# A change to a kernel

A Trainium2 kernel in raw Bass. Each change is traced through the code before it is run; then its result is given, and at the end why.

## The inputs

The reference program's inputs, by name, type and shape:

~~~text
L0_attn_x: float32 [8, 512, 128]
L0_attn_w_qkv: float32 [128, 384]
L0_attn_w_out: float32 [128, 128]
L0_attn_b_out: float32 [128]
L0_ffn_w_gate: float32 [352, 128]
L0_ffn_w_up: float32 [352, 128]
L0_ffn_w_down: float32 [128, 352]
L1_attn_Wq: float32 [128, 128]
L1_attn_bq: float32 [128]
L1_attn_Wk: float32 [128, 128]
L1_attn_bk: float32 [128]
L1_attn_Wv: float32 [128, 128]
L1_attn_bv: float32 [128]
L1_attn_Wo: float32 [128, 128]
L1_attn_bo: float32 [128]
L1_ffn_Wr1: float32 [128, 32]
L1_ffn_br1: float32 [32]
L1_ffn_Wr2: float32 [32, 8]
L1_ffn_br2: float32 [8]
L1_ffn_Ws1: float32 [128, 512]
L1_ffn_bs1: float32 [512]
L1_ffn_Ws2: float32 [512, 128]
L1_ffn_bs2: float32 [128]
L1_ffn_We1: float32 [8, 128, 512]
L1_ffn_be1: float32 [8, 512]
L1_ffn_We2: float32 [8, 512, 128]
L1_ffn_be2: float32 [8, 128]
~~~

## The kernel

This version passes the check below. Parts that the changes do not touch are left out, as marked.

~~~python
import concourse.bass as bass
from concourse import mybir
from concourse.alu_op_type import AluOpType as ALU
from contextlib import ExitStack
FP32 = mybir.dt.float32
BF16 = mybir.dt.bfloat16
I32 = mybir.dt.int32
U32 = mybir.dt.uint32
ACT = mybir.ActivationFunctionType
AX = mybir.AxisListType
P = 128
B, T = 8, 512
# ... lines 13 to 22 left out
E, FE = 8, 512
# ... lines 24 to 30 left out
TS = 256
# ... lines 32 to 35 left out
TILE_SLOTS = (9, 11, 13, 15)
AHEAD = len(TILE_SLOTS)
FIRST_UNITS, FIRST_NEXT = 12, 6
FIRST_SHIFT = 3
NTILE = 2 * B * T // TS + E - 1
NFULL = -(-(2 * (B - 1) * T - E * (TS - 1)) // TS)
WROW = FE + EC * P + EC + P
NW, NX, NRES = 4, 4, 4
LAST = B - 1
# ... lines 45 to 68 left out
def two_layers(nc, x, w_qkv, w_out0, b_out0, w_gate, w_up, w_down, wqT, wkT, wvT, woT, bq, bk, bv, bo,
               wr1, br1, wr2, br2, w1s, b1s, w2s, b2s, wmoe, scratch, rest, xsort, y2, base, out):
    ctx = ExitStack()
    with ctx:
# ... lines 73 to 92 left out
        iota_t, token = sb("iota_t", [P, NTILE]), sb("token", [P, NT])
        minus_half, table_out = sb("minus_half", [P, NT]), sb("table_out", [P, 8 * B + 2 * AHEAD])
# ... lines 95 to 143 left out
        t_exp, t_row = sb("t_exp", [P, NTILE]), sb("t_row", [P, NTILE])
        w_row, x_row = sb("w_row", [P, NTILE], I32), sb("x_row", [P, NTILE], I32)
# ... lines 146 to 148 left out
        aside = sb("aside", [P, NTILE, 2])
        y_row = sb("y_row", [P, NTILE, 2], I32)
        spare = [qs[0][:, :, :].rearrange("p h t -> p (h t)").bitcast(FP32), ks[0][:, :, :].rearrange("p h t -> p (h t)").bitcast(FP32)]
        wbuf = [spare[i // 2][:, i % 2 * WROW:(i % 2 + 1) * WROW] for i in range(NW)]
        xg = [spare[i // 2][:, 2 * WROW + i % 2 * 2 * XW:2 * WROW + (i % 2 + 1) * 2 * XW].rearrange("p (h c) -> p h c", c=XW) for i in range(NX)]
# ... lines 154 to 158 left out
        over_tiles = [spare[i][:, behind_x + 4 * P:behind_x + 4 * P + NTILE * E].rearrange("p (i e) -> p i e", e=E)
                      for i in range(2)]
        after, used = over_tiles
# ... lines 162 to 196 left out
        w_in = [sem(f"w_in{i}") for i in range(NW)]
        xg_in = [sem(f"xg_in{i}") for i in range(NX)]
# ... lines 199 to 241 left out
        def _(pe):
# ... lines 243 to 371 left out
            def router_hidden(b):
                product(("r1", b), wr1_sb[:, :], xnT[1][:, :], rows=32)
            def router_logits(b):
                ring_read(pe, ("r1", b))
                token_product(("lg", b), r1_sb, wr2_sb[:, :], width=E)
# ... lines 377 to 393 left out
                bank = to_ring(("o", b))
                for t in range(NT):
                    for c in range(EC):
                        done = pe.matmul(bank[:, t * P:(t + 1) * P], hs[:, c, t * P:(t + 1) * P], w2_sb[:, c, :],
                                         start=c == 0, stop=c == EC - 1)
                done.then_inc(ring_full, 1)
            def tile_in(i):
                pe.wait_ge(xg_in[i % NX], (i // NX + 1) * 16)
                bank = to_ring(("T", i))
                for h in range(2):
                    done = pe.transpose(bank[:, h * P:(h + 1) * P], xg[i % NX][:, h, 0:P], ident[:, :])
                done.then_inc(ring_full, 1)
            def tile_hidden(i):
                pe.wait_ge(w_in[i % NW], (i // NW + 1) * 16)
                ring_read(pe, ("T", i))
                bank, full = to_pair(("TH", i))
                for c in range(EC):
                    done = pe.matmul(bank[:, c // 2, c % 2 * TS:(c % 2 + 1) * TS], wbuf[i % NW][:, c * P:(c + 1) * P], xgT[i % 2],
                                     start=True, stop=True)
                done.then_inc(full, 1)
            def tile_out(i):
                pair_read(pe, ("TH", i))
                bank, full = to_pair(("TO", i))
                for h in range(2):
                    for c in range(EC):
                        done = pe.matmul(bank[:, 0, h * P:(h + 1) * P], hm[i % 2][:, c, h * P:(h + 1) * P],
                                         wbuf[i % NW][:, FE + c * P:FE + (c + 1) * P], start=c == 0, stop=c == EC - 1)
                done.then_inc(full, 1)
            def work_a(b, k, place):
                at = (k, place)
                if b <= LAST:
                    if at == ((0, "d") if b else (SLOTS - FIRST_UNITS, "a")):
                        max_rows(0, b, 1)
                    if at == (11, "a"):
                        ffn_hidden(b, 0)
                    if at == (12, "a"):
                        ffn_hidden(b, 1)
                    if at == (13, "a"):
                        ffn_hidden(b, 2)
                    if at == (14, "a"):
                        ffn_down(b)
                if 1 <= b < LAST:
                    if at == (0, "a"):
                        norm0(b + 1)
                    if at == (4 if b > 1 else 5, "d"):
                        q0(b + 1)
                    if at == (6 if b > 1 else 7, "d"):
                        k0(b + 1)
                if b >= 2:
                    if at == (4, "a"):
                        sums_transposed(1, b - 2, 0)
                    if at == (5, "a"):
                        sums_transposed(1, b - 2, 2)
                    if at == (6, "a"):
                        attention_transposed(1, b - 2)
                    if at == (7, "a"):
                        attention_out(1, b - 2)
                if b >= 1:
                    if at == (1, "d"):
                        v1(b - 1)
# ... lines 454 to 462 stand in the diff
                    if at == (15, "a"):
                        shared_out(b - 1)
            def work_b(b, k, place):
                at = (k, place)
                if b >= 1 and at == (0, "d"):
                    max_rows(1, b - 1, 1)
                if at == (2, "a"):
                    sums_transposed(0, b, 0)
                if at == (3, "a"):
                    sums_transposed(0, b, 2)
                if at == (4, "a"):
                    attention_transposed(0, b)
                if at == (5, "a"):
                    attention_out(0, b)
                if at == (8, "a"):
                    norm1(b)
                if at == (10 if b < LAST else 9, "a"):
                    q1(b)
                if at == ((10, "d") if b < LAST else (10, "a")):
                    k1(b)
                if b + 1 <= LAST:
                    if at == (1, "d"):
                        quantized_x(b + 1)
                    if at == (3, "d"):
                        v0(b + 1)
                    if at == (6, "b"):
                        gate_pair(b + 1, 0)
                    if at == (7, "b"):
                        gate_pair(b + 1, 1)
                    if at == (8, "b"):
                        up_pair(b + 1, 0)
                    if at == (11, "b"):
                        up_pair(b + 1, 1)
                    if at == (9, "a"):
                        max_rows(0, b + 1, 0)
                    if at == (12, "a"):
                        router_hidden(b)
                    if at == (13, "a"):
                        router_logits(b)
                else:
                    if at == (8, "b"):
                        router_hidden(b)
                    if at == (9, "b"):
                        router_logits(b)
                    if at == (11, "a"):
                        ranks(b)
            def turn_a(b):
                for k in range(SLOTS):
                    if b <= LAST:
                        score_pair(0, b, k, 0)
                    else:
                        flush_sums()
                    work_a(b, k, "a")
                    if b <= LAST:
                        score_pair(0, b, k, 1)
                    work_a(b, k, "b")
                    for unit in units_a(b, k):
                        for i in range(2):
                            maxima(*unit, i)
                    work_a(b, k, "d")
                    flush_sums()
                    if b <= LAST:
                        pending.append((slot_of(0, b, k), 0, b, k))
                    else:
                        tile_step(AHEAD + k)
            def turn_b(b):
                for k in range(SLOTS):
                    if b >= 1:
                        score_pair(1, b - 1, k, 0)
                    else:
                        flush_sums()
                    work_b(b, k, "a")
                    if b >= 1:
                        score_pair(1, b - 1, k, 1)
                    work_b(b, k, "b")
                    for unit in units_b(b, k):
                        for i in range(2):
                            maxima(*unit, i)
                    work_b(b, k, "d")
                    flush_sums()
                    if b >= 1:
# ... lines 544 to 546 left out
            def tile_step(i):
                if i == 0:
                    tile_in(0)
                if i + 1 < NTILE:
                    tile_in(i + 1)
                if i < NTILE:
# ... lines 553 to 603 left out
            for k in range(SLOTS, NTILE + 1 - AHEAD):
# ... lines 605 to 609 left out
                tile_step(AHEAD + k)
# ... lines 611 to 622 left out
        def _(act):
# ... lines 624 to 670 left out
                    wait(act, pv_done, s - NEX + 1)
                bank, free = from_pair(("E", l, b, k, i))
                act.activation(ex[:, s % NEX, 2 * i:2 * i + 2, :], bank[:, :, :], ACT.Exp, scale=SCALE).then_inc(free, 1)
            def sums_out(l, b, n):
                act.wait_ge(pv_done, slot_of(l, b, 8 * n + 8))
                act.copy(pv_sb[:, n, :], acc[:, :]).then_inc(acc_free, 1)
            def max_rows(l, b, half):
                layer, batches = rows_before(l, b)
                wait(act, rows_in[layer][half], batches * N_ROWS)
                bank = from_ring(("m", l, b, half))
                act.copy(nm_hl[:, half, 0, :], bank[0:NH // 2, :]).then_inc(high_ready, 1)
            def router_hidden(b):
                bank = from_ring(("r1", b))
                act.activation(r1_sb[:, :], bank[0:32, :], ACT.Relu, bias=br1_sb[:, 0:1]).then_inc(ring_free, 1)
            def router_exp(b):
                act.wait_ge(lgd_ready, b + 1)
                act.activation(le[:, :, :], le[:, :, :], ACT.Exp).then_inc(le_ready, 1)
            def router_tanh(b):
                act.wait_ge(gd_ready, b + 1)
                act.activation(e2[:, :], e2[:, :], ACT.Tanh, scale=0.25).then_inc(e2_ready, 1)
            def tile_hidden(i):
                bank, free = from_pair(("TH", i))
                for c in range(EC):
                    done = act.activation(hm[i % 2][:, c, :], bank[:, c // 2, c % 2 * TS:(c % 2 + 1) * TS], ACT.Silu,
                                          bias=wbuf[i % NW][:, FE + EC * P + c:FE + EC * P + c + 1])
                done.then_inc(free, 1)
            def work_a(b, k, place):
                at = (k, place)
                if b >= 2 and at == (1, "a"):
                    sums_out(1, b - 2, 1)
                if b <= LAST:
                    if at == (9, "a"):
                        sums_out(0, b, 0)
                    if at == ((0, "d") if b else (SLOTS - FIRST_UNITS, "a")):
                        max_rows(0, b, 1)
                    if at == (11, "a"):
                        copy_out(("hT", b, 0), hqT[:, 0, :])
                    if at == (12, "a"):
                        copy_out(("hT", b, 1), hqT[:, 1, :])
                    if at == (13, "a"):
                        copy_out(("hT", b, 2), hqT[0:FC[2][1], 2, :], rows=FC[2][1])
                if 1 <= b < LAST:
                    if at == (0, "a"):
                        copy_out(("xT0", b + 1), xnT[0][:, :])
                    if at == (4 if b > 1 else 5, "d"):
                        qk_out(0, b + 1, 0)
                    if at == (6 if b > 1 else 7, "d"):
                        qk_out(0, b + 1, 1)
                if b >= 2:
                    if at == (6, "a"):
                        copy_out(("aT", 1, b - 2), attT[:, :])
                if b >= 1:
# ... lines 723 to 731 stand in the diff
            def work_b(b, k, place):
                at = (k, place)
                if at == (1, "a"):
                    sums_out(0, b, 1)
                if b >= 1 and at == (9, "a"):
                    sums_out(1, b - 1, 0)
                if b >= 1 and at == (0, "d"):
                    max_rows(1, b - 1, 1)
                if b + 1 <= LAST and at == (3, "d"):
                    values0(b + 1)
                if at == (4, "a"):
                    copy_out(("aT", 0, b), attT[:, :])
                if at == (8, "a"):
                    copy_out(("xT1", b), xnT[1][:, :])
                if at == (10 if b < LAST else 9, "a"):
                    qk_out(1, b, 0)
                if at == ((10, "d") if b < LAST else (10, "a")):
                    qk_out(1, b, 1)
                if b + 1 <= LAST:
                    if at == (1, "d"):
                        copy_out(("xqT", b + 1), xqT[:, :])
                    if at == (6, "b"):
                        gates(b + 1, 0)
                    if at == (7, "b"):
                        gates(b + 1, 1)
                    if at == (9, "a"):
# ... lines 758 to 764 stand in the diff
                        router_hidden(b)
                    if at == (10, "b"):
                        router_exp(b)
                    if at == (11, "b"):
                        router_tanh(b)
            def turn_a(b):
                for k in range(SLOTS):
                    if b <= LAST:
                        exponentials(0, b, k, 0)
                    work_a(b, k, "a")
                    if b <= LAST:
                        exponentials(0, b, k, 1)
                    work_a(b, k, "b")
                    work_a(b, k, "d")
                    if b > LAST:
                        tile_hidden(AHEAD + k)
            def turn_b(b):
                for k in range(SLOTS):
                    if b >= 1:
                        exponentials(1, b - 1, k, 0)
                    work_b(b, k, "a")
                    if b >= 1:
                        exponentials(1, b - 1, k, 1)
                    work_b(b, k, "b")
                    work_b(b, k, "d")
                    if b == LAST and k in TILE_SLOTS:
                        load_table(ACT.Silu, 8 * B + 2 * TILE_SLOTS.index(k))
                        tile_hidden(TILE_SLOTS.index(k))
                        load_table(ACT.Exp, 8 * B + 2 * TILE_SLOTS.index(k) + 1)
            act.wait_ge(consts_set, 1)
            for a, w in ((0, w_gate), (3, w_up)):
                for c, (f, n) in enumerate(FC):
                    act.dma_start(work[0:n, (a + c) * P:(a + c + 1) * P], w[f:f + n, :]).then_inc(fp4_in, 16)
            act.dma_start(work[:, 6 * P:6 * P + F0], w_down).then_inc(fp4_in, 16)
            copy_out(("xT0", 0), xnT[0][:, :])
            qk_out(0, 0, 0)
            qk_out(0, 0, 1)
            act.wait_ge(vec_set, 1)
            values0(0)
            copy_out("wg", wgT[:, :], width=F0)
# ... lines 805 to 820 left out
            for k in range(SLOTS, NTILE + 1 - AHEAD):
                if k == 20:
                    max_rows(1, LAST, 0)
                if AHEAD + k < NTILE:
                    tile_hidden(AHEAD + k)
# ... lines 826 to 834 left out
        def _(dve):
# ... lines 836 to 905 left out
            def quantize_h(b, i, step):
                h = h_sb[:, 2 * i:2 * i + 2, :].rearrange("p t f -> p (t f)")
                if step == 0:
                    dve.drain()
                    quantize_maxima(h, 2 * F0)
                if step == 1:
                    wait(dve, xq_ready, b + 1)
                    quantize_scales(2 * F0, qsc[i])
                if step == 2:
                    quantize_scaled(h, h, 2 * F0)
                if step == 3:
                    wait(dve, h_ready, 2 * b + i)
                    quantize_binades(h, 2 * F0, binade[:, :]).then_inc(h_scaled, 1)
# ... lines 919 to 956 left out
            def router_sort(b):
                bank = from_ring(("lg", b))
                dve.tensor_tensor(lg[:, :, :], bank[:, 0:NT * E].rearrange("p (t e) -> p t e", e=E),
                                  br2_sb[:, :].unsqueeze(1).broadcast_to([P, NT, E]), ALU.add).then_inc(ring_free, 1)
                dve.drain()
                for t in range(NT):
                    dve.max(lsort[:, t, :], lg[:, t, :])
                dve.drain()
                dve.tensor_tensor(le[:, :, :], lsort[:, :, :], lsort[:, :, 0:1].broadcast_to([P, NT, E]), ALU.subtract).then_inc(lgd_ready, 1)
# ... lines 966 to 1001 left out
            def tile_table(part):
                columns = slice(0, NFULL) if part == 0 else slice(NFULL, NTILE)
# ... lines 1004 to 1062 left out
            def tile_in(i):
                bank = from_ring(("T", i))
                dve.tensor_copy(xgT[i % 2], bank[:, 0:TS]).then_inc(ring_free, 1)
                dve.tensor_scalar(plane[i % 2][:, :], xg[i % NX][:, :, P + 1], t_exp[:, i:i + 1], float(PLANE), ALU.not_equal, ALU.mult)
                dve.scalar_tensor_tensor(no_token[i % 2][:, :], xg[i % NX][:, :, P], 0.0, aside[:, i, :], ALU.is_equal, ALU.mult)
                dve.drain()
                dve.tensor_tensor(plane[i % 2][:, :], plane[i % 2][:, :], xg[i % NX][:, :, P], ALU.add)
                dve.drain()
                dve.tensor_tensor(y_row[:, i, :], plane[i % 2][:, :], no_token[i % 2][:, :], ALU.add).then_inc(y_row_ready, 1)
            def tile_out(i):
                bank, free = from_pair(("TO", i))
                wait(dve, y_out[i % 2], i // 2 * 32)
                bias = wbuf[i % NW][:, WROW - P:WROW]
                dve.tensor_tensor(yo[i % 2].rearrange("p (h c) -> p h c", c=P), bank[:, 0, 0:TS].rearrange("p (h c) -> p h c", c=P),
                                  bias.unsqueeze(1).broadcast_to([P, 2, P]), ALU.add).then_inc(free, 1)
            def tile_step(i):
                if i == 0:
                    tile_in(0)
                if i + 1 < NTILE:
                    tile_in(i + 1)
                if i >= 1:
                    tile_out(i - 1)
            def combine(b):
                if b < LAST:
                    dve.wait_ge(fb_in[b % NRES], 16 * (b // NRES + 1))
                    dst = fb[b % NRES]
                else:
                    dve.drain()
                    dst = macc[:, LAST % 2, :, :]
                dve.wait_ge(yb_in[b % NRES], 32 * (b // NRES + 1))
                for c in range(2):
                    for t in range(NT):
                        done = dve.scalar_tensor_tensor(dst[:, t, :], yb[b % NRES][:, c, t, :], tg[:, b, c, t:t + 1], dst[:, t, :],
                                                        ALU.mult, ALU.add)
                    if c == 0:
                        dve.drain()
                done.then_inc(summed, 1)
            def work_a(b, k, place):
                at = (k, place)
                if b <= LAST:
                    if at == ((0, "d") if b else (SLOTS - FIRST_UNITS, "a")):
                        max_rows(0, b, 1)
                    if at == (2, "m"):
                        quantize_h(b, 1, 0)
                    if at == (2, "c"):
                        quantize_h(b, 1, 1)
                    if at == (3, "m"):
                        quantize_h(b, 1, 2)
                    if at == (3, "c"):
                        quantize_h(b, 1, 3)
                    if at == (14, "a"):
                        ffn_down(b)
                if b + 1 <= LAST:
                    if at == (12, "m"):
                        quantize_x(b + 1, 0)
                    if at == (13, "m"):
                        quantize_x(b + 1, 1)
                    if at == (13, "c"):
                        quantize_x(b + 1, 2)
                    if at == (14, "m"):
                        quantize_x(b + 1, 3)
                if b + 2 <= LAST and at == (14, "c"):
                    norm_stats(0, b + 2)
                    norm_moments(0, b + 2)
                if b >= 2:
                    if at == (4, "a"):
                        sums_divided(1, b - 2, 0)
                    if at == (5, "a"):
                        sums_divided(1, b - 2, 2)
                    if at == (7, "a"):
                        add_projection(1, b - 2)
                if b >= 1:
                    if at == (1, "d"):
                        values1(b - 1)
                    if b - 1 < LAST:
                        if at == (1, "m"):
                            router_choice(b - 1)
                        if at == (6, "m"):
                            gate_difference(b - 1)
                        if at == (8, "b"):
                            places(b - 1)
                        if at == (10, "m"):
                            router_weights(b - 1)
                    if b < B and at == (11 if b == 1 else 9, "a"):
                        max_rows(1, b - 1, 0)
                    if at == (15, "a"):
                        shared_out(b - 1)
            def work_b(b, k, place):
                at = (k, place)
                if b >= 1 and at == (0, "d"):
                    max_rows(1, b - 1, 1)
                if at == (2, "a"):
                    sums_divided(0, b, 0)
                if at == (3, "a"):
                    sums_divided(0, b, 2)
                if at == (5, "a"):
                    add_projection(0, b)
                if at == (5, "m"):
                    norm_stats(1, b)
                if at == (5, "c"):
                    norm_moments(1, b)
                if at == (11, "m"):
                    split_second(1, b)
                if at == (12, "m"):
                    split_third()
                if b + 1 <= LAST:
                    if at == (8, "b"):
                        ffn_up(b + 1, 0)
                    if at == (11, "b"):
                        ffn_up(b + 1, 1)
                    if at == (9, "a"):
                        max_rows(0, b + 1, 0)
                    if at == (9, "c"):
                        quantize_h(b + 1, 0, 0)
                    if at == (10, "m"):
                        quantize_h(b + 1, 0, 1)
                    if at == (10, "c"):
# ... lines 1180 to 1186 stand in the diff
                        router_sort(b)
                    if at == (10, "a"):
                        router_choice(b)
                    if at == (11, "a"):
                        gate_difference(b)
                    if at == (0, "a"):
                        tile_table(0)
                    if at == (11, "b"):
                        places(b)
                    if at == (12, "a"):
                        router_weights(b)
                        tile_table(1)
            def turn_a(b):
                for k in range(SLOTS):
                    work_a(b, k, "a")
                    work_a(b, k, "b")
                    for unit in units_a(b, k):
                        for i in range(2):
                            maxima(*unit, i)
                    work_a(b, k, "d")
                    work_a(b, k, "m")
                    work_a(b, k, "c")
                    if b > LAST:
                        tile_step(AHEAD + k)
            def turn_b(b):
                for k in range(SLOTS):
                    work_b(b, k, "a")
                    work_b(b, k, "b")
                    for unit in units_b(b, k):
                        for i in range(2):
                            maxima(*unit, i)
                    work_b(b, k, "d")
                    work_b(b, k, "m")
                    work_b(b, k, "c")
                    if b == LAST and k in TILE_SLOTS:
                        tile_step(TILE_SLOTS.index(k))
            def quantize_weights(n):
                w = fp4_piece(n)
                width = w.shape[1]
                quantize_maxima(w, width)
# ... lines 1227 to 1255 left out
            for u in range(FIRST_UNITS):
# ... lines 1257 to 1267 left out
                if u == 9:
                    quantize_h(0, 0, 0)
                if u == 10:
                    quantize_h(0, 0, 1)
                if u == 11:
                    quantize_h(0, 0, 2)
                    quantize_h(0, 0, 3)
# ... lines 1275 to 1279 left out
            for k in range(SLOTS, NTILE + 1 - AHEAD):
# ... lines 1281 to 1285 left out
                tile_step(AHEAD + k)
# ... lines 1287 to 1293 left out
        def _(pool):
# ... lines 1295 to 1320 left out
            def second_part(b):
                s = phase(0, b)
                pool.wait_ge(first_ready, 2 * s + 2)
                ring_read(pool, ("k0", b))
                for m in range(2):
                    pool.tensor_tensor(qk_f[:, m, :], qk_f[:, m, :], parts[:, 0, m, :], ALU.subtract).then_inc(rest_ready, 1)
                    pool.wait_ge(rest_ready, 2 * (b - 2) + m + 1)
                    done = pool.tensor_scalar(parts[:, 1, m, :], qk_f[:, m, :], 0.0, None, ALU.add)
                done.then_inc(qk_split, 1)
            def third_part(l, b):
                pool.wait_ge(qk_split, phase(l, b) + 1)
                for m in range(2):
                    done = pool.tensor_tensor(parts[:, 2, m, :], qk_f[:, m, :], parts[:, 1, m, :], ALU.subtract)
                done.then_inc(p3_ready, 1)
# ... lines 1335 to 1347 left out
            def round_h(b, i):
                pool.wait_ge(h_scaled, 2 * b + i + 1)
                round_and_scale(h_sb[:, 2 * i:2 * i + 2, :].rearrange("p t f -> p (t f)"), 2 * F0, binade[:, :], qsc[i], h_ready, 3 * b + 4 + i)
# ... lines 1351 to 1375 left out
                    pool.indirect_dma_start(out=y2[:, :], out_offset=bass.IndirectOffsetOnAxis(ap=y_row[:, i, h:h + 1], axis=0),
                                            in_=yo[i % 2][:, h * P:(h + 1) * P], in_offset=None).then_inc(y_out[i % 2], 16)
            def set_ones(l):
                for n, (rows, first, value) in enumerate([(qs[l][0:HALF], 1, 0.0), (ks[l][0:32], 1, 0.0),
                                                          (ks[l][32:HALF], 1, TWO_ONES), (ks[l][HALF:HALF + 32], 0, TWO_ONES)]):
                    pool.memset(rows[:, first:NH:2, :].bitcast(FP32), value).then_inc(ones_set, 1)
                    pool.wait_ge(ones_set, l * 4 + n + 1)
            pool.memset(work[:, :], 0.0).then_inc(consts_set, 1)
            pool.memset(ident[:, :], 0.0).then_inc(consts_set, 1)
            pool.memset(upper_f[:, :], 1.0).then_inc(consts_set, 1)
            pool.wait_ge(consts_set, 3)
            pool.affine_select(out=ident[:, :], in_=ident[:, :], compare_op=ALU.not_equal, fill=1.0,
                               base=0, pattern=[[-1, P]], channel_multiplier=1).then_inc(consts_set, 1)
            pool.affine_select(out=upper_f[:, :], in_=upper_f[:, :], compare_op=ALU.is_gt, fill=0.0,
                               base=0, pattern=[[1, P]], channel_multiplier=-1)
            pool.iota(iota8[:, :], pattern=[[1, E]], base=0, channel_multiplier=0, allow_small_or_imprecise_dtypes=True)
            pool.iota(ebase[:, :], pattern=[[CAP, E]], base=0, channel_multiplier=0, allow_small_or_imprecise_dtypes=True)
            pool.iota(iota_t[:, :], pattern=[[1, NTILE]], base=0, channel_multiplier=0, allow_small_or_imprecise_dtypes=True)
            pool.iota(aside[:, :, :], pattern=[[2 * TS, NTILE], [2 * P, 2]], base=2 * PLANE, channel_multiplier=2,
                      allow_small_or_imprecise_dtypes=True)
            pool.iota(token[:, :], pattern=[[P, NT]], base=0, channel_multiplier=1,
                      allow_small_or_imprecise_dtypes=True).then_inc(consts_set, 1)
            pool.memset(minus_half[:, :], -0.5).then_inc(consts_set, 1)
            pool.wait_ge(consts_set, 6)
            normalize(0, 0)
            set_ones(0)
            pool.wait_ge(weights_in, 16 * N_WEIGHT_DMAS)
            pool.tensor_tensor(bo_sb[1][:, :], bo_sb[1][:, :], b2_sb[:, :], ALU.add).then_inc(bias_set, 1)
            pool.wait_ge(bias_set, 1)
            residual0(0)
            round_weights(0)
            third_part(0, 0)
            round_x(0)
            normalize(0, 1)
            residual0(1)
            round_weights(1)
            round_weights(2)
            third_part(0, 1)
            pool.wait_ge(p3_ready, 2)
            set_ones(1)
            round_h(0, 0)
            for b in range(B):
                if b >= 1:
                    router_hits(b - 1)
                round_h(b, 1)
                if 1 <= b < LAST:
                    second_part(b + 1)
                    third_part(0, b + 1)
                if b >= 1:
                    scatter(b - 1)
                if b + 1 <= LAST:
                    round_x(b + 1)
                normalize(1, b)
                residual1(b)
                if b + 2 <= LAST:
                    normalize(0, b + 2)
                    residual0(b + 2)
                if b + 1 <= LAST:
                    round_h(b + 1, 0)
                if b == LAST:
                    router_hits(b)
                third_part(1, b)
            scatter(LAST)
            for i in range(NTILE):
                scatter_results(i)
            for i in range(NRES):
                pool.wait_ge(result_out[i], 16 * (B // NRES))
        @block.sync
        def _(sp):
            def load_x(b):
                if b >= 1:
                    sp.wait_ge(acc0_ready, b)
                    sp.wait_ge(xn_ready[0], b)
                sp.dma_start(x_sb[:, :, :], x[b].rearrange("(t p) c -> p t c", p=P)).then_inc(x_in, 16)
            def by_row(l, b, m):
                return scratch[b % 2, l, m].rearrange("h (d n) t -> (h d) n t", n=8)
            def store_early(l, b):
                sp.wait_ge(qk_split, phase(l, b) + 1)
                q, k = by_row(l, b, 0), by_row(l, b, 1)
                for i in range(2):
                    sp.dma_start(q[:, 2 * i:2 * i + 2, :], parts[:, i:i + 1, 0, :].broadcast_to([P, 2, T])).then_inc(early_out, 16)
                    sp.dma_start(k[:, 2 * i:2 * i + 2, :], parts[:, 0:2, 1, :]).then_inc(early_out, 16)
            def store_late(l, b):
                sp.wait_ge(p3_ready, phase(l, b) + 1)
                q, k = by_row(l, b, 0), by_row(l, b, 1)
                sp.dma_start(q[:, 4:6, :], parts[:, 0:2, 0, :]).then_inc(late_out, 16)
                sp.dma_start(q[:, 6:8, :], parts[:, 2:3, 0, :].broadcast_to([P, 2, T])).then_inc(late_out, 16)
                sp.dma_start(k[:, 4:6, :], parts[:, 2:3, 1, :].broadcast_to([P, 2, T])).then_inc(late_out, 16)
                sp.dma_start(k[:, 6:8, :], parts[:, 0:2, 1, :]).then_inc(late_out, 16)
                for m in range(2):
                    sp.dma_start(rest[b % 2, l, m].rearrange("h d t -> (h d) t"), parts[:, NP - 1, m, :]).then_inc(late_out, 16)
# ... lines 1467 to 1475 left out
            def load_stacks(l, b, half):
                if half == 0:
                    sp.wait_ge(late_out, (phase(l, b) + 1) * N_LATE)
                if b >= 1:
                    sp.wait_ge(pv_done, slot_of(l, b - 1, 8 * half + 8))
                for m, dst in ((1, ks[l]), (0, qs[l])):
                    for u in range(2):
                        heads = slice(half * 8 + u, half * 8 + 8, 2)
                        sp.dma_start(dst[main_rows(u), heads, :], scratch[b % 2, l, m, heads].rearrange("h r t -> r h t")).then_inc(stack_in[l][half], 16)
                        sp.dma_start(dst[rest_rows(u), heads, :], rest[b % 2, l, m, heads].rearrange("h d t -> d h t")).then_inc(stack_in[l][half], 16)
# ... lines 1486 to 1494 left out
            def fetch_weights(i):
                first = sp.value_load(w_row[0:1, i:i + 1], min_val=0, max_val=(E - 1) * P)
                if i >= NW:
                    pair_read(sp, ("TO", i - NW))
                sp.dma_start(wbuf[i % NW], wmoe[bass.ds(first, P), :]).then_inc(w_in[i % NW], 16)
            def fetch_tokens(i):
                first = sp.value_load(x_row[0:1, i:i + 1], min_val=0, max_val=ROWS - TS)
                if i >= NX:
                    sp.wait_ge(ring_full, ring.at(("T", i - NX))[1] + 1)
                    sp.wait_ge(y_row_ready, i - NX + 1)
                sp.dma_start(xg[i % NX], xsort[bass.ds(first, TS), :].rearrange("(h p) c -> p h c", p=P)).then_inc(xg_in[i % NX], 16)
# ... lines 1506 to 1541 left out
            load_stacks(0, 0, 0)
            load_stacks(0, 0, 1)
            load_x(2)
            store_early(0, 1)
            load_max(0, 1, [0])
            load_rows(0, 0, 0)
            load_max(0, 1, [1])
            store_late(0, 1)
            load_max(0, 1, [2, 3])
            load_rows(0, 0, 1)
            for b in range(B + 1):
                if 1 <= b <= LAST:
                    load_rows(0, b, 1)
                if 2 <= b <= LAST:
                    load_stacks(1, b - 1, 1)
                if b == 1:
                    load_stacks(1, 0, 1)
                if 1 <= b and b + 2 <= LAST:
                    load_x(b + 2)
                if 1 <= b and b + 1 <= LAST:
                    store_early(0, b + 1)
                    load_max(0, b + 1)
                    store_late(0, b + 1)
                if b > LAST:
                    continue
                if b >= 2:
                    store_base(b - 2)
                if b >= 1:
                    load_rows(1, b - 1, 0)
                if b + 1 <= LAST:
                    load_stacks(0, b + 1, 0)
                if b >= 1:
                    load_rows(1, b - 1, 1)
                if b + 1 <= LAST:
                    load_stacks(0, b + 1, 1)
                if b + 1 <= LAST:
                    load_rows(0, b + 1, 0)
                if b == LAST:
                    sp.wait_ge(tiles_ready, 1)
                    fetch_weights(0)
                    sp.wait_ge(scattered, 16 * 8 * LAST)
                    fetch_tokens(0)
                    fetch_tokens(1)
                    for i in range(1, NW):
# ... lines 1586 to 1610 stand in the diff
                if i == NFULL - 1:
                    sp.wait_ge(tiles_ready, 2)
                if i == NFULL:
                    sp.wait_ge(zero_out, 16 * E)
                    sp.wait_ge(scattered, 16 * 8 * B)
                fetch_tokens(i)
                fetch_weights(i)
            load_rows(1, LAST, 1)
            sp.wait_ge(y_out[0], 32 * ((NTILE + 1) // 2))
            sp.wait_ge(y_out[1], 32 * (NTILE // 2))
            for b in range(B):
                if b >= NRES:
                    store_result(b - NRES)
                load_results(b)
                if b < NRES:
                    load_base(b)
            for b in range(NRES, B):
                if b < LAST:
                    load_base(b)
            for b in range(B - NRES, LAST):
                store_result(b)
            store_result(LAST)
def kernel(**inputs):
    import numpy as np
    import concourse.bacc as bacc
    from concourse.bass_utils import run_bass_kernel_spmd
    def a(name):
        return np.asarray(inputs[name])
    w1 = a("L1_ffn_We1")
    w2 = a("L1_ffn_We2").reshape(E, EC, P, P).transpose(0, 2, 1, 3).reshape(E, P, EC * P)
    b1 = a("L1_ffn_be1").reshape(E, EC, P).transpose(0, 2, 1)
    arrays = {
        "x": a("L0_attn_x"),
        "w_qkv": a("L0_attn_w_qkv"), "w_out0": a("L0_attn_w_out"), "b_out0": a("L0_attn_b_out"),
        "w_gate": a("L0_ffn_w_gate"), "w_up": a("L0_ffn_w_up"), "w_down": a("L0_ffn_w_down"),
        "wqT": a("L1_attn_Wq").T, "wkT": a("L1_attn_Wk").T, "wvT": a("L1_attn_Wv").T, "woT": a("L1_attn_Wo").T,
        "bq": a("L1_attn_bq"), "bk": a("L1_attn_bk"), "bv": a("L1_attn_bv"), "bo": a("L1_attn_bo"),
        "wr1": a("L1_ffn_Wr1"), "br1": a("L1_ffn_br1"), "wr2": a("L1_ffn_Wr2"), "br2": a("L1_ffn_br2"),
        "w1s": a("L1_ffn_Ws1"), "b1s": a("L1_ffn_bs1").reshape(EC, P).T,
# ... lines 1650 to 1659 left out
    y2 = nc.dram_tensor("y2", (3 * PLANE + 2 * NTILE * TS, P), FP32, kind="Internal").ap()
# ... lines 1661 to 1665 left out
~~~

## The check

Each version is built for the chip and then run in the instruction-level simulator with its race detector on. The run must end, and the outputs must be finite and agree with the reference within bounds. A version can fail by a data race, a semaphore race, a deadlock, NaN or inf, wrong values, a read of memory that it has not written, or a refusal by the build. The simulator fills memory that was never written with NaN and refuses most reads of bytes that still belong to an earlier tile.

## Change 1, to the kernel above

~~~diff
--- before.py
+++ after.py
@@ -454,9 +454,9 @@
                     if b - 1 < LAST:
                         if at == (8, "a"):
                             ranks(b - 1)
-                    if at == (2, "d"):
+                    if at == (7, "b"):
                         shared_hidden(b - 1, 0)
-                    if at == (3, "d"):
+                    if at == (8, "b"):
                         shared_hidden(b - 1, 1)
                     if b < B and at == (11 if b == 1 else 9, "a"):
                         max_rows(1, b - 1, 0)
@@ -723,9 +723,9 @@
                     if b - 1 < LAST:
                         if at == (8, "b"):
                             router_tanh(b - 1)
-                    if at == (2, "d"):
+                    if at == (7, "b"):
                         shared_hidden(b - 1, 0)
-                    if at == (3, "d"):
+                    if at == (8, "b"):
                         shared_hidden(b - 1, 1)
                     if b < B and at == (11 if b == 1 else 9, "a"):
                         max_rows(1, b - 1, 0)
@@ -758,7 +758,7 @@
                         max_rows(0, b + 1, 0)
                     if at == (12, "a"):
                         router_hidden(b)
-                    if at == (14, "b"):
+                    if at == (15, "b"):
                         router_exp(b)
                 else:
                     if at == (8, "b"):
@@ -1180,7 +1180,7 @@
                         quantize_h(b + 1, 0, 2)
                     if at == (11, "c"):
                         quantize_h(b + 1, 0, 3)
-                    if at == (13, "a"):
+                    if at == (14, "m"):
                         router_sort(b)
                 else:
                     if at == (9, "b"):
@@ -1586,25 +1586,33 @@
                         fetch_weights(i)
                     for i in range(2, NX + 1):
                         fetch_tokens(i)
+                    fetch_tokens(NX + 1)
                     fetch_weights(NW)
+                    fetch_tokens(NX + 2)
+                    fetch_weights(NW + 1)
                 store_early(1, b)
                 load_max(1, b)
                 if b == LAST:
-                    for i in (1, 2):
-                        fetch_tokens(NX + i)
-                        fetch_weights(NW + i)
+                    fetch_tokens(NX + 3)
+                    fetch_weights(NW + 2)
                 store_late(1, b)
+                if b == LAST:
+                    fetch_tokens(NX + 4)
+                    fetch_weights(NW + 3)
                 if b == 0:
                     sp.wait_ge(ones_set, 8)
-                load_stacks(1, b, 0)
-            for i in range(NX + 3, NTILE):
-                if i == AHEAD + 4:
+                if b < LAST:
+                    load_stacks(1, b, 0)
+            for i in range(NX + 5, NTILE):
+                if i == AHEAD + 6:
+                    load_stacks(1, LAST, 0)
+                if i == AHEAD + 12:
                     sp.wait_ge(ends_ready, 1)
                     for e in range(E):
                         clear_behind(e)
                 if i == AHEAD + 8:
                     load_stacks(1, LAST, 1)
-                if i == AHEAD + 12:
+                if i == AHEAD + 14:
                     store_base(LAST - 1)
                 if i == AHEAD + 23:
                     load_rows(1, LAST, 0)
~~~

### Trace

1. Hunks in order.
- PE `work_a`: `shared_hidden(b - 1, 0/1)` moves from slots 2d/3d to 7b/8b. It touches its banks and, on ACT, `hs`.
- ACT `work_a`: the same move for the reading side.
- ACT `work_b`, b < LAST: `router_exp(b)` moves from 14b to 15b. It touches `le`, `lgd_ready`, `le_ready`.
- DVE `work_b`, b < LAST: `router_sort(b)` moves from 13a to 14m. It touches the ("lg", b) ring bank, `lg`, `lsort`, `le`, `ring_free`, `lgd_ready`.
- SP: the prefetch of tile tokens and weights in the last turn is spread differently, and the tile loop starts at NX+5 instead of NX+3. `load_stacks(1, LAST, 0)` moves to i == AHEAD+6, `clear_behind` appears at AHEAD+12, and `store_base(LAST - 1)` moves to AHEAD+14. Touched, among others: `wbuf`, `xg`, `w_in`, `xg_in`, `stack_in[1][0]`, `qs[1]`, `ks[1]`.

2. Does `shared_hidden` stay paired? PE and ACT both move to 7b and 8b. Within slot 8 on PE, `ranks(b - 1)` at "a" precedes it. On ACT, `router_tanh(b - 1)` at 8b stands in the lines before it. Its output must exist before `shared_out(b - 1)` at (15, "a"), whose matmul reads `hs[:, c, ...]`; 8b is still earlier. For b == 8 the slots 7 and 8 also exist in `turn_a(8)`. The body of `shared_hidden` is left out, so the exact bank waits cannot be shown. The program order is consistent on both engines.

3. Does router data arrive in time? PE writes the logits in `router_logits(b)` at (13, "a"). DVE reads them with `from_ring(("lg", b))` at 14m and increments `lgd_ready`. ACT waits `act.wait_ge(lgd_ready, b + 1)` at 15b, after the producer's slot. The first DVE reader of the sorted values in the next turn is `router_choice(b - 1)` at (1, "m"), and the exponentials are wanted at `gate_difference(b - 1)`, (6, "m"). Both follow. DVE order changes relative to the maxima of slots 13 and 14. The ring bookkeeping and `maxima` are left out, so whether an out-of-order release matters stays unseen. For b == LAST the `else` branches are unchanged.

4. Constants for the SP part: NW = NX = 4, AHEAD = 4, LAST = 7, and NTILE = 2·8·512/256 + 8 − 1 = 39. Every tile 0..38 needs one `fetch_tokens` and one `fetch_weights`.

5. Token list after the change: 0, 1 explicitly; 2, 3, 4 from `range(2, NX + 1)`; then NX+1 = 5, NX+2 = 6, NX+3 = 7, NX+4 = 8; then the loop `range(NX + 5, NTILE)` gives 9..38. That is complete. The unchanged condition `i == NFULL` lies later: NFULL = ceil((7168 − 2040)/256) = ceil(20.03) = 21, inside the loop, as is NFULL − 1 = 20.

6. Weight list after the change: 0 explicitly; 1, 2, 3 from `range(1, NW)`; then `fetch_weights(NW)` = 4, `fetch_weights(NW + 1)` = 5, `fetch_weights(NW + 2)` = 6, `fetch_weights(NW + 3)` = 7; then the loop gives 9..38. Is 8 issued anywhere? The old form is the cross-check: 4, then NW+1 = 5 and NW+2 = 6, then a loop from NX+3 = 7, with no gap. The new explicit list ends at 7, while the loop now starts at 9. No printed line issues `fetch_weights(8)`, and the diff prints this region whole from the weights loop to the loop body. Tile 8's weights are never fetched.

7. What waits on it? PE `tile_hidden(8)` does `pe.wait_ge(w_in[i % NW], (i // NW + 1) * 16)`, which is `w_in[0] >= 48`. Increments of `w_in[0]` come from tiles 0 and 4, 16 each, so it stands at 32. The next increment would be from `fetch_weights(12)`.

8. Can `fetch_weights(12)` supply it? It first runs `pair_read(sp, ("TO", i - NW))`, that is ("TO", 8), since i >= NW. That waits until tile 8's output bank has been read by DVE `tile_out(8)`. PE `tile_out(8)` follows `tile_hidden(8)` on the PE queue, since `tile_out(i)` waits `pair_read(pe, ("TH", i))`. PE is held at `w_in[0] >= 48`, so ("TO", 8) is never filled or read, and SP is held before the only DMA that could raise the semaphore. Does SP stop even earlier? Loop trips 9, 10 and 11 wait on ("TO", 5), ("TO", 6), ("TO", 7). Their weights (tiles 5, 6, 7) are fetched, so those can finish. The token side at 12 waits for the transpose ("T", 8) and `y_row_ready >= 9`. Tokens 8 are loaded and `tile_in(8)` comes one tile ahead of its hidden step, so that passes. The cycle closes at 12.

9. Could another engine fetch the weights? The only printed increment of `w_in` is in SP's `fetch_weights`. ACT's `tile_hidden(8)` waits on PE's ("TH", 8) bank, so it does not help.

10. Does moving `load_stacks(1, LAST, 0)` close an earlier cycle? It now follows `fetch_weights(9)`, which needs ("TO", 5) read. DVE does that in `tile_step(6)`, at the end of slot 2 of `turn_a(8)`. PE would stop earlier if a unit of `units_a(8, k)` for k ≤ 2 waited for these stacks. `units_a` is left out, so that stays open; such a stop would be the same kind of failure.

11. Does delaying `store_early(1, 7)` hurt? `fetch_weights(5)` before it waits ("TO", 1), read in `tile_step(2)` at slot 13 of `turn_b(7)`. `store_late(1, 7)` follows `fetch_weights(6)`, waiting ("TO", 2), read in `tile_step(3)` at slot 15, as before. `fetch_tokens(7)` needs tile 3's transpose, in `tile_step(2)`. `fetch_weights(7)` needs ("TO", 3), in `tile_step(4)` at slot 0 of `turn_a(8)`. No printed consumer before those points needs the later stores.

12. `clear_behind` now precedes `fetch_tokens(16)`, still before the `zero_out` wait at i == 21. `store_base(6)` at 18 is only later. Neither is reached.

13. Weighing: the skipped index 8 is independent of schedule. PE waits for `w_in[0]` at 48 with only 32 available, and SP waits for PE's tile 8 before adding the rest. The unseen ring order of step 3 and the unit order of step 10 are only possible faults. The forecast is a hang in the tile phase, before any output comparison.

Verdict before the run: it deadlocks (chance of passing: 3 in 100).

### Result

The version deadlocked.

~~~text
DeadlockException: Deadlock detected!
simulate(): machine quiescent with 17 timeline(s) still parked — deadlock:
  core 0 I-11612: parked on SemWait { wait: SyncWait { sync_type: semaphore, id: 103, ant_name: Some("mx_full0"), wait_mode: sem_ge_imm, wait_value: Some(343), wait_reg: None }, receive_overhead_ns: 11 }
  core 0 I-12997: parked on SemWait { wait: SyncWait { sync_type: semaphore, id: 106, ant_name: Some("mx_free0"), wait_mode: sem_ge_imm, wait_value: Some(343), wait_reg: None }, receive_overhead_ns: 8 }
  core 0 I-15583: parked on SemWait { wait: SyncWait { sync_type: semaphore, id: 106, ant_name: Some("mx_free0"), wait_mode: sem_ge_imm, wait_value: Some(343), wait_reg: None }, receive_overhead_ns: 0 }
  core 0 I-5955: parked on SemWait { wait: SyncWait { sync_type: semaphore, id: 170, ant_name: Some("w_in0"), wait_mode: sem_ge_imm, wait_value: Some(48), wait_reg: None }, receive_overhead_ns: 12 }
  core 0 I-8878: parked on SemWait { wait: SyncWait { sync_type: semaphore, id: 105, ant_name: Some("mx_full2"), wait_mode: sem_ge_imm, wait_value: Some(342), wait_reg: None }, receive_overhead_ns: 8 }
[cut]
~~~

## Trying a fix

Steps 6 to 8 of the trace found this fault: I-5955 waits for w_in0 to reach 48, the wait of `tile_hidden(8)`, while `fetch_weights(0)` and `fetch_weights(4)` give 32. The missing call belongs before the loop that starts at `NX + 5`.

~~~diff
--- before.py
+++ after.py
@@ -1600,4 +1600,5 @@
                     fetch_tokens(NX + 4)
                     fetch_weights(NW + 3)
+                    fetch_weights(NW + 4)
                 if b == 0:
                     sp.wait_ge(ones_set, 8)
~~~

The added call raises w_in0 from 32 to 48, and weights 0 to 38 are then each fetched once. It waits for ("TO", 4), which DVE reads in `tile_step(5)`, before the ("TO", 5) that `fetch_weights(9)` already needs. PE had reached tile 8, so the possible stop of step 10 at slots up to 2 did not occur. A race or a later order fault in `clear_behind` or the moved stacks may still have been hidden. Chance of passing: 82 in 100.

The patched version passed the check.

The run confirms that the added `fetch_weights(NW + 4)` cures the hang in the simulator; the patched version was not run on a chip. The patch keeps every move of the change. The remaining risks named in the forecast, in `clear_behind` and the moved stacks, did not show. The other hunks were tested only together.

## Why change 1 failed

The rule comes from the code: each tile's weight fetch adds 16 to its slot's semaphore, and the count that PE waits for assumes that no tile is skipped. The original loop started at NX + 3 = 7, after weights up to 6. A chip would hang too: the Trainium skill's page on debugging hangs lists unsatisfiable semaphore waits as a cause. Not run there.

The trace in hindsight. The forecast was right, by the real cause; step 6 decided it and step 7 gave the printed value 48.

Step 8 is likely false in "Their weights (tiles 5, 6, 7) are fetched, so those can finish" and "The cycle closes at 12": the printed counts 342 and 343 fit tile 7's output standing behind `tile_hidden(8)` on PE, so SP would stop at trip 11. The PE `tile_step` order is left out, so step 8 guessed there. Step 13 repeats the guess in "SP waits for PE's tile 8": SP would wait for tile 7's output, which PE writes only after its stop at tile 8.

Steps 2, 3 and 10 left doubts on unseen bodies. The patched version keeps the `shared_hidden` places, `router_sort` at 14m and `load_stacks(1, LAST, 0)` at AHEAD + 6, and it passed, which clears those doubts for this check.

To carry over. When a prefetch is split between explicit calls and a loop whose start moves, list every index for each stream separately and compare the semaphore total with the consumer's wait; then check which earlier work is queued behind the blocked wait.
